# A change to a kernel

A Trainium2 kernel in raw Bass. Each change is traced through the code before it is run; then its result is given, and at the end why.

## The inputs

From the reference program:

~~~python
kernel_name = 'mk_adj_ffn_d2_adj_r2_599d93'
~~~

The reference program's inputs, by name, type and shape:

~~~text
x: float32 [64, 128, 128]
adj: int32 [128, 128]
L0_gnn_W: float32 [8, 128, 16]
L0_gnn_a_src: float32 [8, 16]
L0_gnn_a_dst: float32 [8, 16]
L0_gnn_beta_tilde: float32 []
L0_gnn_W_out: float32 [128, 128]
L0_ffn_W_fx: float32 [512, 128]
L0_ffn_b_fx: float32 [512]
L0_ffn_W_x: float32 [512, 128]
L0_ffn_b_x: float32 [512]
L0_ffn_W_slice: float32 [64, 64]
L0_ffn_b_slice: float32 [64]
L0_ffn_temperature: float32 [1, 8, 1, 1]
L0_ffn_hy_in_w: float32 [1168, 512]
L0_ffn_hy_conv_w: float32 [640, 3]
L0_ffn_hy_conv_b: float32 [640]
L0_ffn_hy_dt_bias: float32 [8]
L0_ffn_hy_A_log: float32 [8]
L0_ffn_hy_D: float32 [8]
L0_ffn_hy_fcD_w: float32 [8, 512]
L0_ffn_hy_norm_w: float32 [512]
L0_ffn_hy_out_w: float32 [512, 512]
L0_ffn_out_w: float32 [128, 512]
L0_ffn_out_b: float32 [128]
L1_gnn_W: float32 [128, 128]
L1_gnn_a: float32 [256, 1]
L1_ffn_router_w: float32 [8, 128]
L1_ffn_w1: float32 [8, 341, 128]
L1_ffn_w2: float32 [8, 128, 341]
L1_ffn_w3: float32 [8, 341, 128]
~~~

## The kernel

This version passes the check below. Parts that the changes do not touch are left out, as marked.

~~~python
from contextlib import ExitStack
import concourse.bass as bass
from concourse import mybir
F32 = mybir.dt.float32
BF16 = mybir.dt.bfloat16
I32 = mybir.dt.int32
ALU = mybir.AluOpType
ACT = mybir.ActivationFunctionType
AX = mybir.AxisListType
ds = bass.ds
P = 128
H0, DH = 8, 16
HF, PF = 8, 64
G = 64
NS = 64
DI = HF * PF
CD = DI + 2 * NS
KC = DI // P
# ... lines 19 to 22 left out
def wait(eng, sem, n):
    if isinstance(n, int) and n <= 0:
        return
    eng.wait_ge(sem, n)
def pipelined(eng, total, unroll, stages):
    last = max(lag for lag, _ in stages)
# ... lines 29 to 42 left out
def build(nc, io, out, stop=99, start=0):
# ... lines 44 to 46 left out
    with ExitStack() as root:
# ... lines 48 to 63 left out
        IDF = tile(root, "IDF", [P, P])
        IDB = tile(root, "IDB", [P, P], BF16)
        PS = root.enter_context(nc.psum_tensor("PS", [P, 8, 512], F32))
        def bank(k, n=512, parts=P, col=0):
            return PS[0:parts, k, col:col + n]
# ... lines 69 to 72 left out
        C = dict(nc=nc, io=io, sem=sem, tile=tile, X=X, X3=X3, ST=ST, MU=MU, RS=RS, LT6=LT6, IDF=IDF, IDB=IDB,
# ... lines 74 to 90 left out
def load_x(C, s_const, s_x):
    nc, io, X, B, sem = C["nc"], C["io"], C["X"], C["B"], C["sem"]
    CH = 8
    with nc.Block() as block:
        @block.sync
        def _(sp):
            sp.dma_start(C["IDF"][:, :], io["c_id"]).then_inc(s_const, 16)
# ... lines 98 to 143 left out
def project(C, tag, ctx, wcols, load, VS):
    nc, B, NQ, sem, tile, PS = C["nc"], C["B"], C["NQ"], C["sem"], C["tile"], C["PS"]
# ... lines 146 to 150 left out
    with nc.Block() as block:
# ... lines 152 to 175 left out
        def _(pe):
            def trans(q, r):
                pe.wait_ge(s_xn, q + 1)
                wait(pe, s_xnT, q - 1)
                for j in range(4):
                    last = pe.transpose(PS[:, r % 2, j * P:(j + 1) * P], xn[:, r % 2, j, :], C["IDF"][:, :])
# ... lines 182 to 192 left out
def factors(C, tag, ctx, S, Dd, NH, cf, bf, KT):
    nc, B, NQ, sem, tile, PS = C["nc"], C["B"], C["NQ"], C["sem"], C["tile"], C["PS"]
# ... lines 195 to 208 left out
    with nc.Block() as block:
        @block.vector
        def _(dve):
# ... lines 212 to 218 left out
            for c in range(nch):
                dve.tensor_scalar(diag[0:w, c * w:(c + 1) * w], C["IDF"][0:w, 0:w], dmax[0:w, c:c + 1], None, ALU.mult)
# ... lines 221 to 251 left out
        def _(pe):
            pe.wait_ge(s_c, 1)
            for c in range(nch):
                last = pe.transpose(PS[0:w, 0, c * P:(c + 1) * P], dc[:, c * w:(c + 1) * w], C["IDF"][:, :])
# ... lines 256 to 265 left out
def gnn0(C):
    nc, io, B, NQ, sem, tile, PS = C["nc"], C["io"], C["B"], C["NQ"], C["sem"], C["tile"], C["PS"]
    IDF = C["IDF"]
    WC = P + 2 * H0
    with ExitStack() as ctx:
# ... lines 271 to 287 left out
        class Load:
# ... lines 289 to 301 left out
            def vector(self, dve):
# ... lines 303 to 310 left out
                dve.sem_inc(self.s_wz, 1)
        project(C, "a_", ctx, WC, Load(), VS)
        with nc.Block() as block:
# ... lines 314 to 342 left out
            def _(pe):
                pe.wait_ge(s_m3, 1)
                pe.transpose(PS[:, 0, 0:P], lb[:, :], IDF[:, :]).then_inc(s_mt, 1)
        with ExitStack() as c2:
            factors(C, "a_", c2, V3[:, :, P:P + H0], V3[:, :, P + H0:P + 2 * H0], H0, cf[:, :], bf[:, :], KT)
        with ExitStack() as c2:
# ... lines 349 to 360 left out
            with nc.Block() as block:
                @block.gpsimd
                def _(pool):
                    pool.memset(VX[:, :, :], 0.0)
                    pool.drain()
                    def values(b, r):
# ... lines 367 to 369 left out
                        pool.tensor_tensor(vx[:, :, 0:DH],
                                           VS[:, ds(b * WC, P)].rearrange("p (h f) -> p h f", f=DH),
                                           bb.unsqueeze(2).broadcast_to([P, H0, DH]), ALU.mult)
# ... lines 373 to 375 left out
                        pool.tensor_tensor(CV[:, r % 2, :].rearrange("p (h w) -> p h w", w=W32), vx[:, 0:HS, :],
                                           cc.unsqueeze(2).broadcast_to([P, HS, W32]), ALU.mult).then_inc(s_vx, 1)
                    def edges(b, r):
                        pool.wait_ge(s_ra, b + 1)
                        pt = PT[:, r % 2, 0:HS * P].rearrange("p (h i) -> p h i", i=P)
                        pool.tensor_tensor(pt, pt, MT[:, :].unsqueeze(1).broadcast_to([P, HS, P]),
# ... lines 382 to 384 left out
                def _(pe):
                    def spread(b, r):
                        wait(pe, s_pt, b - 1)
                        wait(pe, s_ra, b - 1)
                        col = (b - r) * (P // 4)
                        for h in range(H0):
                            o = PS[:, 2 * (r % 2) + h // 4, (h % 4) * P:(h % 4 + 1) * P]
                            k = (r * H0 + h) * P
                            last = pe.matmul(o, sel[0:96, k:k + P], KT[0:96, ds(col, P)], start=True, stop=True)
# ... lines 394 to 408 left out
                    def turn(b, r):
                        pe.wait_ge(s_ac, b + 1)
                        wait(pe, s_hn, b)
                        for k in range(2):
                            last = pe.transpose(PS[:, 5, k * P:(k + 1) * P], AV[:, r % 2, k * P:(k + 1) * P], IDF[:, :])
                        last.then_inc(s_bk, 1)
                    def trans(b, r):
                        pe.wait_ge(s_hn, b + 1)
                        wait(pe, s_hc, b)
                        pe.transpose(PS[:, 6, 0:P], hn[:, r % 2, :], IDF[:, :]).then_inc(s_ht, 1)
# ... lines 419 to 424 left out
                def _(dve):
# ... lines 426 to 435 left out
                    def norm(b, r):
# ... lines 437 to 441 left out
                        dve.tensor_tensor(hn[:, r % 2, :].rearrange("p (h f) -> p h f", f=DH), o[:, :, 0:DH],
                                          rec[:, r % 2, :].unsqueeze(2).broadcast_to([P, H0, DH]),
# ... lines 444 to 470 left out
def ffn0(C):
    nc, io, B, sem, tile, PS = C["nc"], C["io"], C["B"], C["sem"], C["tile"], C["PS"]
    IDF, IDB = C["IDF"], C["IDB"]
    NG = B // GB
    NW2 = 18
    NT = GB // 2
    N = GB * G
    with ExitStack() as ctx:
# ... lines 479 to 510 left out
        with ExitStack() as c2, nc.Block() as block:
# ... lines 512 to 549 left out
            def _(pe):
                pe.wait_ge(s_w, 96)
                for h in range(HF):
                    pe.matmul(PS[:, 0, h * G:(h + 1) * G], WxR[:, h * P:(h + 1) * P], WsT[:, :], start=True, stop=True)
                for h in range(HF):
# ... lines 555 to 557 left out
            def _(dve):
# ... lines 559 to 568 left out
                def by_head(ap, parts):
                    return ap.unsqueeze(2).broadcast_to([parts, HF, G])
# ... lines 571 to 573 left out
                dve.tensor_tensor(r3, PS[0:1, 1, :].rearrange("p (h g) -> p h g", g=G),
                                  bsl[:, :].unsqueeze(1).broadcast_to([1, HF, G]), ALU.add)
# ... lines 576 to 617 left out
        nm = T("nm", [P, HF], BF16)
        mT = T("mT", [8, P], BF16)
        E = T("E", [P, DI])
        Z = T("Z", [P, HF])
        rZ = T("rZ", [P, HF])
# ... lines 623 to 638 left out
        xd = T("xd", [P, NT * 8])
# ... lines 640 to 644 left out
        Wl = T("Wl", [P, N])
        Wu = T("Wu", [P, N])
        XX = T("XX", [P, 3, N])
# ... lines 648 to 650 left out
        (s_xn, s_tr, s_xnT, s_lg, s_nm, s_mt, s_mT, s_lm, s_E, s_sw, s_T, s_swt, s_swT, s_Tn, s_Tt, s_TT, s_rt, s_R,
         s_st, s_sth, s_stl, s_z, s_tz, s_zs, s_u, s_c0, s_c1, s_tc, s_cx, s_dt, s_v, s_sp, s_dv, s_Rf, s_seg, s_Dec,
         s_cb, s_CB, s_W, s_Wp, s_xt, s_xd, s_xq, s_xs, s_XX, s_Y, s_yg, s_ygh, s_ygl, s_ygd, s_sq, s_sqs, s_ss, s_ms, s_sd, s_R8, s_ot,
         s_otT, s_U, s_UU, s_UV, s_o, s_X, s_null) = (sem("b2_" + x) for x in
                      ("xn tr xnT lg nm mt mT lm E sw T swt swT Tn Tt TT rt R st sth stl z tz zs u c0 c1 tc cx dt v sp "
                       "dv Rf seg Dec cb CB W Wp xt xd xq xs XX Y yg ygh ygl ygd sq sqs ss ms sd R8 ot otT U UU UV o X null").split())
# ... lines 657 to 674 left out
        with nc.Block() as block:
            @block.tensor
            def _(pe):
                def front(g, k, par):
                    j, p = k // 4, k % 4
                    b = g * GB + j
                    if p == 0 and j < GB:
                        pe.wait_ge(s_xn, b + 1)
                        wait(pe, s_mT, b)
                        pe.transpose(PS[:, 4, 0:P], xn[:, j % 2, 0:P], IDF[:, :]).then_inc(s_tr, 1)
                    if p == 1:
# ... lines 686 to 690 left out
                        if j >= 1:
# ... lines 692 to 699 left out
                            for c in range(KC):
                                last = pe.transpose(PS[:, 7, c * P:(c + 1) * P], sw[:, (j - 1) % 2, c * P:(c + 1) * P],
                                                    IDF[:, :])
# ... lines 703 to 707 left out
                    if p == 3:
                        if j < GB:
                            pe.wait_ge(s_mT, b + 1)
                            pe.matmul(PS[:, 5, :], mT[:, :], SELH[:, :], start=False, stop=True,
                                      skip_group_check=True).then_inc(s_lm, 1)
                        if j >= 1:
                            wait(pe, s_Tn, b)
                            wait(pe, s_swT, b)
                            for c in range(KC):
                                last = pe.transpose(PS[:, 7, c * P:(c + 1) * P], Tn[:, c * P:(c + 1) * P], IDF[:, :])
                            last.then_inc(s_Tt, 1)
                def back(g, par, more):
                    pts = [0]
                    def point():
                        if more and pts[0] < POINTS:
                            front(g + 1, pts[0], 1 - par)
                        pts[0] += 1
                    def split3(o, wh_, wl_, xh_, xl_, s, n=KC, arrive=None):
                        for k in range(n):
                            if arrive is not None:
                                pe.wait_ge(s_stl, arrive + k + 1)
                            pe.matmul(o, wh_(k), xh_(k), start=(k == 0), stop=False)
                            pe.matmul(o, wh_(k), xl_(k), start=False, stop=False)
                            last = pe.matmul(o, wl_(k), xh_(k), start=False, stop=(k == n - 1))
                        if s is not None:
                            last.then_inc(s, 1)
                        return last
                    wait(pe, s_X, g * GB)
                    pe.sem_inc(s_null, 1)
                    pe.transpose(PS[0:32, 2, 0:64], RT[0:64, :], IDF[0:64, 0:64])
                    pe.transpose(PS[0:32, 3, 0:64], RT[64:128, :], IDF[64:128, 64:128]).then_inc(s_rt, 1)
                    wait(pe, s_TT, g * GB + GB)
                    wait(pe, s_UU, g * GB)
                    wait(pe, s_UV, g * GB)
                    def tokens(c):
                        for h2 in range(2):
                            h = 2 * c + h2
                            pe.matmul(PS[64 * h2:64 * h2 + 64, c, :], WfxT[:, h * 64:h * 64 + 64],
                                      TT[:, :, h * G:(h + 1) * G], start=True, stop=False)
                    def bias(c):
                        pe.matmul(PS[:, c, :], BFX[:, c * P:(c + 1) * P], R[:, :], start=False,
                                  stop=True).then_inc(s_st, 1)
                    tokens(0)
                    tokens(1)
                    pe.wait_ge(s_R, g + 1)
                    bias(0)
                    bias(1)
                    point()
                    for c in (2, 3):
                        tokens(c)
                        bias(c)
                    point()
                    for m in range(9):
                        if 4 <= m < 8:
                            wait(pe, s_zs, g * 4 + m - 3)
                        elif m == 8:
                            pe.wait_ge(s_c1, g * 5 + 1)
                        split3(PS[:, m % 4, :], lambda k: winh[:, k, m * P:(m + 1) * P],
                               lambda k: winl[:, k, m * P:(m + 1) * P], lambda k: sth[:, k, :],
                               lambda k: stl[:, k, :], s_z if m < 4 else s_u, arrive=g * 4 if m == 0 else None)
                        point()
                    pe.wait_ge(s_c1, g * 5 + 2)
                    for t in range(NT):
                        q = slice(t * P, (t + 1) * P)
                        last = split3(PS[:, 1, t * 16:(t + 1) * 16], lambda k: sth[:, k, q], lambda k: stl[:, k, q],
                                      lambda k: winh[:, k, 1152:1168], lambda k: winl[:, k, 1152:1168], None)
                    last.then_inc(s_dt, 1)
                    point()
                    pe.wait_ge(s_c1, g * 5 + 3)
                    for k in range(KC):
                        pe.wait_ge(s_cx, g * 5 + k + 1)
                        last = pe.matmul(PS[0:8, 2, :], fcT[:, k * 8:(k + 1) * 8], cx[:, k, :],
                                         start=(k == 0), stop=(k == KC - 1))
                    last.then_inc(s_xq, 1)
                    pe.wait_ge(s_cx, g * 5 + 5)
                    pe.sem_inc(s_null, 1)
                    for j in range(GB):
                        last = pe.matmul(PS[64 * (j % 2):64 * (j % 2) + 64, 3, (j // 2) * G:(j // 2 + 1) * G],
                                         cB[:, 0, j * G:(j + 1) * G], cB[:, 1, j * G:(j + 1) * G], start=True, stop=True)
                    last.then_inc(s_cb, 1)
                    point()
                    pe.wait_ge(s_xs, g + 1)
                    pe.sem_inc(s_null, 1)
                    for t in range(NT):
                        last = pe.transpose(PS[:, 2, t * 8:(t + 1) * 8], xdh[:, t * P:(t + 1) * P], IDF[0:8, 0:8])
                    last.then_inc(s_xd, 1)
                    for t in range(NT):
                        n = g * NT + t
                        pe.wait_ge(s_Rf, n * 2 + 1)
                        wait(pe, s_Dec, n)
# ... lines 798 to 828 stand in the diff
                    pe.wait_ge(s_ygl, g * (NT - 1) + NT - 1)
                    pe.wait_ge(s_ygd, g + 1)
                    for i in range(KC):
                        m = (i + 1) % KC
                        if i == 2:
                            pe.wait_ge(s_sqs, g * NT + NT)
                            for w in range(-1, GB):
                                lo, hi = max(w, 0), min(w + 2, GB)
                                q = slice(64 * (lo - w), 64 * (hi - w))
                                last = pe.matmul(PS[q, 0, w + 1:w + 2], sq[:, 0, lo * G:hi * G], ON1[:, :],
                                                 start=True, stop=True)
                            last.then_inc(s_ss, 1)
                        if m == 0:
                            pe.wait_ge(s_ms, g + 1)
                        split3(PS[:, m, :], lambda k: whoh[:, k, m * P:(m + 1) * P],
# ... lines 844 to 857 stand in the diff
                                                     WoT2[q, c * P:(c + 1) * P], start=True, stop=True)
                            last.then_inc(s_U, 1)
                            point()
                        if j >= 1:
                            b = g * GB + j - 1
                            pe.wait_ge(s_UU, b + 1)
                            pe.wait_ge(s_UV, b + 1)
                            wait(pe, s_X, b - 1)
                            o = PS[:, 2 + (j - 1) % 2, 0:P]
                            pe.matmul(o, ONB[:, :], OBP[:, :], start=True, stop=False)
                            for c in range(KC):
                                last = pe.matmul(o, swT[:, par, j - 1, c * P:(c + 1) * P],
                                                 UU[:, (j - 1) % 2, c * P:(c + 1) * P], start=False, stop=(c == KC - 1))
                            last.then_inc(s_o, 1)
                    assert pts[0] >= POINTS
                groups(pe, front, back)
            @block.vector
            def _(dve):
                dve.memset(xn[:, :, P:P + 1], 1.0)
                dve.memset(CBl[:, :, :], 0.0)
                dve.memset(CBu[:, :, :], 0.0)
                dve.drain()
                def norm(g, j):
                    b = g * GB + j
                    wait(dve, s_T, b - 1)
                    normalise(C, dve, xn[:, j % 2, 0:P], b).then_inc(s_xn, 1)
                def front(g, k, par):
                    j, p = k // 4, k % 4
                    b = g * GB + j
                    if p == 0:
                        if j == 0:
                            norm(g, 0)
                        if j >= 1:
                            i = (j - 1) % 2
                            wait(dve, s_E, b)
                            e3 = E[:, :].rearrange("p (h g) -> p h g", g=G)
                            dve.tensor_reduce(Z[:, :], e3, AX.X, ALU.add)
                            dve.drain()
                            dve.reciprocal(rZ[:, :], Z[:, :])
                            dve.drain()
                            wait(dve, s_swt, b - 2)
                            dve.tensor_tensor(sw[:, i, :].rearrange("p (h g) -> p h g", g=G), e3,
                                              rZ[:, :].unsqueeze(2).broadcast_to([P, HF, G]), ALU.mult).then_inc(s_sw, 1)
                    if p == 1 and j < GB:
                        dve.wait_ge(s_lg, b + 1)
                        wait(dve, s_mt, b)
                        dve.tensor_reduce(nm[:, :], PS[:, 5, :].rearrange("p (h g) -> p h g", g=G),
                                          AX.X, ALU.max, negate=True).then_inc(s_nm, 1)
                    if p == 2 and j >= 1:
                        wait(dve, s_T, b)
                        t3 = PS[:, 6, 0:387].rearrange("p (c n) -> p c n", n=129)
                        dve.tensor_copy(sn[:, 0:3], t3[:, :, P])
                        dve.tensor_copy(sn[:, 3:4], PS[:, 4, 256 + P:257 + P])
                        dve.drain()
                        dve.tensor_scalar(rs[:, :], sn[:, :], 1e-5, None, ALU.add)
                        dve.drain()
                        dve.reciprocal(rs[:, :], rs[:, :])
                        dve.drain()
                        wait(dve, s_Tt, b - 1)
                        dve.tensor_tensor(Tn[:, 0:384].rearrange("p (c n) -> p c n", n=P), t3[:, :, 0:P],
                                          rs[:, 0:3].unsqueeze(2).broadcast_to([P, 3, P]), ALU.mult)
                        dve.tensor_scalar(Tn[:, 384:512], PS[:, 4, 256:256 + P], rs[:, 3:4], None, ALU.mult)
                        if j == 1:
                            wait(dve, s_rt, g)
                        dve.tensor_tensor(RT[:, (j - 1) * KC:j * KC], sn[:, :], rs[:, :], ALU.mult)
                        dve.drain().then_inc(s_Tn, 1)
                    if p == 3 and j < GB - 1:
                        norm(g, j + 1)
                def back(g, par, more):
                    pts = [0]
                    def point():
                        if more and pts[0] < POINTS:
                            front(g + 1, pts[0], 1 - par)
                        pts[0] += 1
                    dve.wait_ge(s_rt, g + 1)
                    wait(dve, s_st, g * 4)
                    for h2 in range(2):
                        last = dve.tensor_tensor(R[32 * h2:32 * h2 + 32, :].rearrange("p (b g) -> p b g", g=G),
                                                 PS[0:32, 2 + h2, 0:G].unsqueeze(1).broadcast_to([32, GB, G]),
                                                 Rm[:, :].unsqueeze(2).broadcast_to([32, GB, G]), ALU.mult)
                    last.then_inc(s_R, 1)
                    def token_low(c):
                        dve.wait_ge(s_sth, g * 4 + c + 1)
                        dve.tensor_tensor(stl[:, c, :], PS[:, c, :], sth[:, c, :], ALU.subtract).then_inc(s_stl, 1)
                    point()
                    token_low(0)
                    token_low(1)
                    token_low(2)
                    token_low(3)
                    point()
                    def gate(m):
                        dve.wait_ge(s_tz, g * 4 + m + 1)
                        dve.scalar_tensor_tensor(zs[:, m, :], tn[:, m % 2, :], 1.0, PS[:, m, :], ALU.add, ALU.mult)\
                           .then_inc(s_zs, 1)
                    def taps(m):
                        dve.wait_ge(s_c0, g * 5 + m + 1)
                        u = PS[:, m % 4, :].rearrange("p (b l) -> p b l", l=G)
                        dst = (cx[:, m, :] if m < KC else Dec[:, :]).rearrange("p (b l) -> p b l", l=G)
                        dve.scalar_tensor_tensor(dst[:, :, 1:], u[:, :, 0:G - 1], cw[:, 3 * m + 1:3 * m + 2],
                                                 dst[:, :, 1:], ALU.mult, ALU.add)
                        dve.drain()
                        dve.scalar_tensor_tensor(dst[:, :, 2:], u[:, :, 0:G - 2], cw[:, 3 * m:3 * m + 1],
                                                 dst[:, :, 2:], ALU.mult, ALU.add)
                        dve.drain().then_inc(s_c1, 1)
                    def silu(m):
                        dve.wait_ge(s_tc, g * 5 + m + 1)
                        if m < KC:
                            dve.scalar_tensor_tensor(cx[:, m, :], tn[:, m % 2, :], 1.0, cx[:, m, :], ALU.add, ALU.mult)\
                               .then_inc(s_cx, 1)
                        else:
                            for i in range(2):
                                q = slice(64 * i, 64 * i + 64)
                                last = dve.scalar_tensor_tensor(cB[:, i, :], tn[q, m % 2, :], 1.0, Dec[q, :],
                                                                ALU.add, ALU.mult)
                            dve.drain().then_inc(s_cx, 1)
                    for m in range(4):
                        point()
                        gate(m)
                    for m in range(5):
                        point()
                        taps(m)
                        if m >= 1:
                            silu(m - 1)
                    dve.wait_ge(s_dt, g + 1)
                    wait(dve, s_Rf, g * NT * 2)
                    v, e, l = dv[:, 0, :], dv[:, 1, :], dv[:, 2, :]
                    v3 = v.rearrange("p (t h) -> p t h", h=16)
                    dve.tensor_tensor(v3, PS[:, 1, 0:NT * 16].rearrange("p (t h) -> p t h", h=16),
                                      dtb[:, :].unsqueeze(1).broadcast_to([P, NT, 16]), ALU.add)
                    dve.drain().then_inc(s_v, 1)
                    dve.scalar_tensor_tensor(e, v, -1.0, v, ALU.mult, ALU.max)
                    dve.drain().then_inc(s_dv, 1)
                    silu(4)
                    dve.wait_ge(s_sp, g + 1)
                    dve.scalar_tensor_tensor(v, v, 0.0, l, ALU.max, ALU.add)
                    dve.drain()
                    dve.tensor_tensor(dtA[:, :].rearrange("p (t h) -> p t h", h=16), v3,
                                      nA[:, :].unsqueeze(1).broadcast_to([P, NT, 16]), ALU.mult)
                    dve.drain().then_inc(s_dv, 1)
                    point()
                    dve.wait_ge(s_xd, g + 1)
                    dve.tensor_tensor(xd[:, :].rearrange("p (t h) -> p t h", h=8),
                                      PS[:, 2, 0:NT * 8].rearrange("p (t h) -> p t h", h=8),
                                      Dp[:, :].unsqueeze(1).broadcast_to([P, NT, 8]), ALU.add)
                    dve.wait_ge(s_cb, g + 1)
                    wait(dve, s_Wp, g * NT)
                    cbp = PS[:, 3, 0:NT * G].rearrange("p (t l) -> p t l", l=G)
                    dve.tensor_tensor(CBl[:, :, 1:], cbp[:, :, 0:G - 1],
                                      LTM[:, 1:].unsqueeze(1).broadcast_to([P, NT, G - 1]), ALU.mult)
                    dve.tensor_tensor(CBu[:, :, 0:G - 1], cbp[:, :, 1:],
                                      UTM[:, 0:G - 1].unsqueeze(1).broadcast_to([P, NT, G - 1]), ALU.mult)
                    dve.drain().then_inc(s_CB, 1)
                    point()
                    for t in range(NT):
                        n = g * NT + t
# ... lines 1013 to 1023 stand in the diff
                                          CBl[:, t, :].unsqueeze(1).broadcast_to([P, 8, G]), ALU.mult).then_inc(s_W, 1)
                        point()
                        point()
                        for r in range(2):
                            dve.wait_ge(s_Y, n * 2 + r + 1)
                            z4 = zs[:, :, (2 * t + r) * G:(2 * t + r + 1) * G]
                            dve.tensor_tensor(z4, PS[:, 2 + r, 0:256].rearrange("p (c l) -> p c l", l=G), z4,
                                              ALU.mult).then_inc(s_yg, 1)
                        point()
                        if t == NT - 1:
                            dve.wait_ge(s_ygh, n + 1)
                            dve.tensor_tensor(pair_cols(ygl, t), pair_cols(zs, t), pair_cols(ygh, t),
                                              ALU.subtract).then_inc(s_ygd, 1)
                        point()
                    point()
                    point()
                    dve.wait_ge(s_ss, g + 1)
                    wait(dve, s_UU, g * GB)
                    for h2 in range(2):
                        q = slice(64 * h2, 64 * h2 + 64)
                        dve.tensor_scalar(R8[q, :], PS[q, 0, 1 - h2:1 - h2 + GB], 1.0 / DI, 1e-5, ALU.mult, ALU.add)
                    dve.drain().then_inc(s_ms, 1)
                    point()
                    dve.wait_ge(s_sd, g + 1)
                    dve.reciprocal(R8[:, :], R8[:, :])
                    dve.drain().then_inc(s_R8, 1)
                    point()
                    for j in range(GB + 1):
                        if j < GB:
                            b = g * GB + j
                            dve.wait_ge(s_U, b + 1)
                            wait(dve, s_o, b - 1)
                            dve.tensor_scalar(UU[64:128, j % 2, :], PS[64:128, 1, :], R8[64:128, j:j + 1],
                                              None, ALU.mult).then_inc(s_UV, 1)
                            point()
                        if j >= 1:
                            b = g * GB + j - 1
                            dve.wait_ge(s_o, b + 1)
                            dve.tensor_tensor(C["xs"](b), PS[:, 2 + (j - 1) % 2, 0:P], C["xs"](b), ALU.add).then_inc(s_X, 1)
                            dve.drain()
                            dve.bn_stats(C["ST"][:, ds(b * 6, 6)], C["xs"](b))
                groups(dve, front, back)
            @block.gpsimd
            def _(pool):
                def ranges(n, t):
                    wait(pool, s_seg, n)
                    for d, M in enumerate((LTM, UTM)):
                        pool.tensor_tensor(
                            Rf[:, d, :].rearrange("p (h l) -> p h l", l=G),
                            dtA[:, t * 16 + 8 * d:t * 16 + 8 * d + 8].unsqueeze(2).broadcast_to([P, 8, G]),
                            M[:, :].unsqueeze(1).broadcast_to([P, 8, G]), ALU.mult).then_inc(s_Rf, 1)
                def back(g):
                    pool.wait_ge(s_dv, g * 2 + 2)
                    ranges(g * NT, 0)
                    for t in range(NT):
                        n = g * NT + t
                        if t == 0:
                            pool.wait_ge(s_CB, g + 1)
                        pool.wait_ge(s_Dec, n + 1)
                        wait(pool, s_Y, n * 2)
                        pool.tensor_tensor(Wu[:, :].rearrange("p (h l) -> p h l", l=G),
                                           Dec[:, :].rearrange("p (h l) -> p h l", l=G),
                                           CBu[:, t, :].unsqueeze(1).broadcast_to([P, 8, G]), ALU.mult).then_inc(s_Wp, 1)
                        if t < NT - 1:
                            ranges(n + 1, t + 1)
                        if t >= 1:
                            low(n - 1, t - 1)
                    low(g * NT + NT - 1, NT - 1)
                def low(n, t):
                    if t < NT - 1:
                        pool.wait_ge(s_ygh, n + 1)
                        pool.tensor_tensor(pair_cols(ygl, t), pair_cols(zs, t), pair_cols(ygh, t),
                                           ALU.subtract).then_inc(s_ygl, 1)
                    pool.wait_ge(s_sq, n + 1)
                    s4 = pair_cols(sq, t)
                    pool.tensor_tensor(s4[:, 0:2, :], s4[:, 0:2, :], s4[:, 2:4, :], ALU.add)
                    pool.drain()
                    pool.tensor_tensor(s4[:, 0, :], s4[:, 0, :], s4[:, 1, :], ALU.add).then_inc(s_sqs, 1)
                back(0)
                if NG > 1:
# ... lines 1104 to 1106 left out
            def _(act):
# ... lines 1108 to 1133 left out
                def back(g, par, more):
# ... lines 1135 to 1153 left out
                    def tap(m):
# ... lines 1155 to 1157 left out
                        else:
                            wait(act, s_W, g * NT)
                            wait(act, s_Wp, g * NT)
# ... lines 1161 to 1184 left out
                    for t in range(NT):
                        n = g * NT + t
                        act.wait_ge(s_seg, n + 1)
                        wait(act, s_W, n)
                        wait(act, s_Wp, n)
# ... lines 1190 to 1198 left out
                    for i in range(KC):
# ... lines 1200 to 1206 left out
                        act.copy(otT[:, m, :], PS[:, m, :]).then_inc(s_otT, 1)
# ... lines 1208 to 1229 left out
def gnn1(C):
    nc, io, B, NQ, sem, tile, PS = C["nc"], C["io"], C["B"], C["NQ"], C["sem"], C["tile"], C["PS"]
    IDF = C["IDF"]
    WC = P + 2
    with ExitStack() as ctx:
# ... lines 1235 to 1249 left out
        class Load:
# ... lines 1251 to 1271 left out
            def vector(self, dve):
# ... lines 1273 to 1279 left out
                dve.sem_inc(self.s_wz, 1)
# ... lines 1281 to 1284 left out
        with nc.Block() as block:
            @block.tensor
            def _(pe):
                pe.transpose(PS[:, 0, 0:P], mf[:, :], IDF[:, :]).then_inc(s_mt, 1)
# ... lines 1289 to 1294 left out
        with ExitStack() as c2:
# ... lines 1296 to 1310 left out
            with nc.Block() as block:
                @block.gpsimd
                def _(pool):
                    def values(q, r):
# ... lines 1315 to 1318 left out
                        pool.tensor_tensor(vx[:, :, 0:P], v[:, :, 0:P], bb.unsqueeze(2).broadcast_to([P, 4, P]),
# ... lines 1320 to 1329 left out
                def _(pe):
# ... lines 1331 to 1345 left out
                    def turn(q, r):
                        pe.wait_ge(s_xb, q + 1)
                        wait(pe, s_xc, q)
                        for j in range(4):
                            last = pe.transpose(PS[:, 6, j * P:(j + 1) * P], XB[:, r % 2, j, :], IDF[:, :])
# ... lines 1351 to 1408 left out
def moe(C, out):
    nc, io, B, sem, tile, PS = C["nc"], C["io"], C["B"], C["sem"], C["tile"], C["PS"]
    IDF = C["IDF"]
    NTG = B // 4
    with ExitStack() as ctx:
# ... lines 1414 to 1416 left out
        with ExitStack() as c2:
# ... lines 1418 to 1425 left out
            with nc.Block() as block:
                @block.vector
                def _(dve):
                    def by(a):
                        return a[:, :].unsqueeze(2).broadcast_to([P, B, E8])
# ... lines 1431 to 1433 left out
                    r8b = r8[:, :].unsqueeze(1).broadcast_to([P, B, E8])
# ... lines 1435 to 1439 left out
                    dve.tensor_tensor(S, by(C["MU"]), cs[:, :].unsqueeze(1).broadcast_to([P, B, E8]), ALU.mult)
# ... lines 1441 to 1456 left out
                    for k, m in enumerate((m1, m2)):
# ... lines 1458 to 1475 left out
                    for k, m in enumerate((m1, m2)):
# ... lines 1477 to 1507 left out
        with nc.Block() as block:
            @block.tensor
            def _(pe):
                def prep(g):
                    pe.wait_ge(s_xn, g * 4 + 4)
                    wait(pe, s_xl, g)
                    for j in range(4):
                        last = pe.transpose(PS[:, 7, j * P:(j + 1) * P], xn[:, j, :], IDF[:, :])
# ... lines 1516 to 1655 left out
def host_inputs(a):
# ... lines 1657 to 1680 left out
    for h2 in range(2):
        for ch in range(4):
            bfm[h2, :, ch, ch, h2, :] = 1.0
# ... lines 1684 to 1723 left out
~~~

## The check

Each version is built for the chip and then run in the instruction-level simulator with its race detector on. The run must end, and the outputs must be finite and agree with the reference within bounds. A version can fail by a data race, a semaphore race, a deadlock, NaN or inf, wrong values, a read of memory that it has not written, or a refusal by the build. The simulator fills memory that was never written with NaN and refuses most reads of bytes that still belong to an earlier tile.

## Change 1, to the kernel above

~~~diff
--- before.py
+++ after.py
@@ -798,31 +798,33 @@
                         pe.matmul(PS[:, 0, :], UF[:, :], Rf[:, 0, :], start=True, stop=False)
                         pe.wait_ge(s_Rf, n * 2 + 2)
                         pe.matmul(PS[:, 0, :], UB[:, :], Rf[:, 1, :], start=False, stop=True).then_inc(s_seg, 1)
-                        wait(pe, s_XX, n)
+                        wait(pe, s_XX, n * 3)
                         pe.wait_ge(s_v, g + 1)
                         for c in range(KC):
                             last = pe.transpose(PS[:, 1, c * P:(c + 1) * P], cx[:, c, t * P:(t + 1) * P], IDF[:, :])
                         last.then_inc(s_xt, 1)
                         point()
-                        pe.wait_ge(s_XX, n + 1)
-                        pe.wait_ge(s_W, n + 1)
-                        pe.wait_ge(s_Wp, n + 1)
                         if t == 0:
                             pe.wait_ge(s_CB, g + 1)
                         for r in range(2):
                             wait(pe, s_yg, (n - 1) * 2 + r + 1)
                             q = slice(64 * r, 64 * r + 64)
+                            pe.wait_ge(s_XX, n * 3 + 1)
                             for c in range(KC):
-                                col = c * G
-                                pe.matmul(PS[:, 2 + r, col:col + G], XX[q, 2, c * P:(c + 1) * P],
-                                          IDF[q, 64 * r:64 * r + 64], start=True, stop=False)
-                                for h2 in range(2):
-                                    h = 2 * c + h2
-                                    o = PS[64 * h2:64 * h2 + 64, 2 + r, col:col + G]
-                                    pe.matmul(o, XX[q, 0, h * 64:(h + 1) * 64], Wl[q, h * G:(h + 1) * G],
-                                              start=False, stop=False)
-                                    last = pe.matmul(o, XX[q, 1, h * 64:(h + 1) * 64], Wu[q, h * G:(h + 1) * G],
-                                                     start=False, stop=True)
+                                pe.matmul(PS[:, 2 + r, c * G:(c + 1) * G], XX[q, 2, c * P:(c + 1) * P],
+                                          IDF[q, 64 * r:64 * r + 64], start=(c == 0), stop=False,
+                                          skip_group_check=True)
+                            if r == 0:
+                                pe.wait_ge(s_XX, n * 3 + 3)
+                                pe.wait_ge(s_W, n + 1)
+                                pe.wait_ge(s_Wp, n + 1)
+                                pe.sem_inc(s_null, 1)
+                            for h in range(HF):
+                                h2 = h % 2
+                                o = PS[64 * h2:64 * h2 + 64, 2 + r, (h // 2) * G:(h // 2 + 1) * G]
+                                for d, Wd in enumerate((Wl, Wu)):
+                                    last = pe.matmul(o, XX[q, d, h * 64:(h + 1) * 64], Wd[q, h * G:(h + 1) * G],
+                                                     start=False, stop=(d == 1), skip_group_check=True)
                             last.then_inc(s_Y, 1)
                             point()
                         point()
@@ -844,14 +846,18 @@
                                lambda k: whol[:, k, m * P:(m + 1) * P], lambda k: ygh[:, k, :],
                                lambda k: ygl[:, k, :], s_ot)
                         point()
-                    pe.wait_ge(s_otT, g * 4 + 4)
                     for j in range(GB + 1):
                         if j < GB:
                             b = g * GB + j
                             wait(pe, s_UU, b)
                             wait(pe, s_UV, b)
+                            if j == 0:
+                                pe.wait_ge(s_otT, g * 4 + 3)
                             pe.sem_inc(s_null, 1)
-                            for c in range(KC):
+                            for c in (1, 2, 3, 0):
+                                if j == 0 and c == 0:
+                                    pe.wait_ge(s_otT, g * 4 + 4)
+                                    pe.sem_inc(s_null, 1)
                                 for h2 in range(2):
                                     q = slice(64 * h2, 64 * h2 + 64)
                                     last = pe.matmul(PS[q, h2, c * P:(c + 1) * P], otT[q, c, j * G:(j + 1) * G],
@@ -1013,11 +1019,10 @@
                         dve.wait_ge(s_xt, n + 1)
                         wait(dve, s_Y, n * 2)
                         x3 = PS[:, 1, :].rearrange("p (h c) -> p h c", c=64)
-                        for i, s in enumerate((v[:, t * 16:t * 16 + 8], v[:, t * 16 + 8:t * 16 + 16],
-                                               xd[:, t * 8:t * 8 + 8])):
-                            last = dve.tensor_tensor(XX[:, i, :].rearrange("p (h c) -> p h c", c=64), x3,
-                                                     s.unsqueeze(2).broadcast_to([P, 8, 64]), ALU.mult)
-                        last.then_inc(s_XX, 1)
+                        for i, s in ((2, xd[:, t * 8:t * 8 + 8]), (0, v[:, t * 16:t * 16 + 8]),
+                                     (1, v[:, t * 16 + 8:t * 16 + 16])):
+                            dve.tensor_tensor(XX[:, i, :].rearrange("p (h c) -> p h c", c=64), x3,
+                                              s.unsqueeze(2).broadcast_to([P, 8, 64]), ALU.mult).then_inc(s_XX, 1)
                         dve.wait_ge(s_Dec, n + 1)
                         dve.tensor_tensor(Wl[:, :].rearrange("p (h l) -> p h l", l=G),
                                           Dec[:, :].rearrange("p (h l) -> p h l", l=G),
~~~

### Trace

**Step 1. Hunks in order.**
- PE, chunk loop: the wait before the `cx` transposes into bank 1 goes from `n` to `n * 3`. The waits on `s_XX`, `s_W` and `s_Wp` at the head of the Y part are removed. Each r now waits for `s_XX` at `n * 3 + 1`. The four XX[2] matmuls into bank 2+r come first, with start only at c=0. At r=0 come waits for `s_XX` `n * 3 + 3`, `s_W` and `s_Wp`, and then 16 accumulating matmuls.
- PE, U part: `pe.wait_ge(s_otT, g * 4 + 4)` before the loop is removed. At j=0 there is a wait for `g * 4 + 3`, c runs 1, 2, 3, 0, and the wait for 4 stands before c=0. Touched: otT, banks 0 and 1.
- DVE: the XX slices are written in the order 2, 0, 1, and each raises `s_XX`.

**Step 2. Counts on `s_XX`.** DVE now adds 3 per chunk. For n=0 the values are 1 (slice 2), 2 (slice 0) and 3 (slice 1). For n=1 they are 4, 5, 6. PE at n=0 skips `wait(pe, s_XX, 0)`, waits for 1 before reading XX[2], and for 3 before XX[0] and XX[1]. At n=1 it waits for 3 before overwriting bank 1, which means all three DVE reads of bank 1 for chunk 0 are complete. In group g the count continues, because n = g*NT + t. All increments come from VectorE, whose queue is strict FIFO, so each value has one meaning. The printed lines hold no other waiter on `s_XX`; the left-out ACT lines cannot be checked for one.

**Step 3. Is XX overwritten while PE still reads it?** DVE keeps `wait(dve, s_Y, n * 2)`. `s_Y` rises on the last matmul of each r, and the Trainium skill's TensorE page states that matmuls complete in program order. At n=1 DVE waits for 2, after both r of chunk 0. The new slice order does not matter to that wait.

**Step 4. Accumulation bits in bank 2+r.** At c=0, `start=(c == 0)` writes `PS[:, 2 + r, 0:64]` on all 128 partitions, so the bits of the whole bank are cleared in all four quadrants and those of columns 0:64 are set. c=1 writes 64:128 without start; the bits there are clear, so it overwrites and sets them. c=2 and c=3 do likewise up to 256. Then h=0, d=0 writes partitions 0:64, columns 0:64, where bits are set, so it adds. h=1 adds on partitions 64:128. h=7 adds at columns 192:256. Every column gets the D term plus two terms, as in the old order. No other start in that bank falls in between within this code; `point()` comes after `s_Y`. The sums are right.

**Step 5. Do the moved waits leave bank 2 or 3 open?** Bank 2 at t=0 was last read by the DVE op that makes `xd`. XX[2] follows it on the same queue, and the wait for `n * 3 + 1` comes after. Bank 3 at t=0 was read for CBl and CBu, and `pe.wait_ge(s_CB, g + 1)` stays ahead. At later t, `wait(pe, s_yg, (n - 1) * 2 + r + 1)` covers the readers: at n=1, r=0 it waits for 1, r=1 for 2. Row tiles: r=0 uses rows 0:64 and bank 2, r=1 rows 64:128 and bank 3, so one bank sees one row tile here.

**Step 6. Wl and Wu.** The first read of either comes after the `s_W` and `s_Wp` waits at r=0; at r=1 those values still hold. The XX[2] matmuls take only XX and IDF. Nothing opens here.

**Step 7. U part, operands.** Before it, `m = (i + 1) % KC` gives products in banks 1, 2, 3, 0. ACT runs `act.copy(otT[:, m, :], PS[:, m, :]).then_inc(s_otT, 1)` per i. The line choosing m on ACT is left out; following PE's order, count g*4+3 means otT slices 1, 2, 3 are written, and +4 adds slice 0. The reads `otT[q, c, ...]` for c=1, 2, 3 after 3 and c=0 after 4 then match their producer. On the read side the split is sound.

**Step 8. U part, destination.** Which banks do those early matmuls write? The output is `PS[q, h2, c * P:(c + 1) * P]`. At g=0, j=0, c=1, h2=0 this is partitions 0:64 of bank 0, columns 128:256. Bank 0 holds the `split3` result for m=0, which is the fourth product. Its reader is ACT's copy of `PS[:, 0, :]` over all 512 columns, whose completion makes `s_otT` 4. PE has waited only for 3. Can anything else order the pair?
- `wait(pe, s_UU, b)` and `wait(pe, s_UV, b)` at b=0 are skipped; at b = g*GB they concern the previous group.
- `s_ms` was waited before the m=0 product was written, so it cannot follow its copy.
- `pe.sem_inc(s_null, 1)` waits for nothing on ACT.
- `point()` after the last i may run `front(g + 1, ...)`, but only with more true; in the last group it does nothing.

So in the last group at least, the write to bank 0 and the ACT read of bank 0 have no order between them. The removed wait for `g * 4 + 4` was what held PE back.

**Step 9. Does it occur in practice?** PE issues the 12 matmuls of m=0 while ACT copies bank 3. Once that copy is done, the count is 3, and PE goes straight from the last m=0 matmul to U. ACT's copy of bank 0 can begin only when `s_ot` for that product arrives, the same moment. The matmul at c=1 therefore lands during or before the copy: both a write over values not yet read and the TensorE-write against ScalarE-read meeting in one bank × quadrant that the PSUM page describes as a collision. If ACT used another order of m, bank 0 or 1 would still need its own copy finished, and no wait would be stronger.

**Step 10. Bank 1 and later j.** Bank 1 was copied first, so h2=1 is safe under that order. For j of 1 or more, `s_otT` is already at 4 and the waits on `s_UU` and `s_UV` for the previous U hold. Only j=0 is exposed.

**Step 11. Weighing.** The Y part and the tripled count hold on the printed lines, and no wait lacks its increments, so no deadlock is expected. Wrong otT slice 0 values could follow, but the unordered pair on bank 0 is met first by the race detector. The forecast is a data race between PE's U matmul at j=0, c=1, h2=0 and ACT's copy of bank 0.

Verdict before the run: it fails with a data race (chance of passing: 3 in 100).

### Result

The version failed with a data race.

~~~text
PsumBankConflict: PSUM bank conflict (core 0): Activation READ(PS) and the earlier PE WRITE(PS) both use PSUM bank 0, partitions 0-31, and nothing orders them: the earlier instruction is PE instruction #2397 and engine Activation is only synchronized with PE instructions through #2392.
Prior Instruction I-3006 :  PE Matmult out=[dt.float32@PS_set+384:[[4096, 64], [1, 128]]] in=[dt.float32@t_b_WoT2_set+384:[[512, 64], [1, 128]], dt.float32@t_b_cx_set+1536:[[2048, 64], [1, 64]]] start_tensor_calc=True stop_tensor_calc=True tile_size=(64, 64) tile_position=(0, 0) 
Current Instruction I-8316 : ACT TensorCopy wait:S[b2_ot]>=4 out=[dt.float32@t_b_cx_set:[[2048, 128], [1, 512]]] in=[dt.float32@PS_set:[[4096, 128], [1, 512]]]  update:S[b2_otT]++1
~~~

## Trying a fix

Step 8 found it: PE #2397, writing at PS+384 with `otT` at +1536 (c=3, h2=0), is unordered with ACT's fourth copy from bank 0 (`b2_ot` >= 4). Bank 1 alone is free at count 3, so its h2=1 matmuls can start early.

~~~diff
--- before.py
+++ after.py
@@ -855,9 +855,9 @@
                                 pe.wait_ge(s_otT, g * 4 + 3)
                             pe.sem_inc(s_null, 1)
-                            for c in (1, 2, 3, 0):
-                                if j == 0 and c == 0:
-                                    pe.wait_ge(s_otT, g * 4 + 4)
-                                    pe.sem_inc(s_null, 1)
-                                for h2 in range(2):
+                            for h2 in (1, 0):
+                                for c in (1, 2, 3, 0):
+                                    if j == 0 and h2 == 1 and c == 0:
+                                        pe.wait_ge(s_otT, g * 4 + 4)
+                                        pe.sem_inc(s_null, 1)
                                     q = slice(64 * h2, 64 * h2 + 64)
                                     last = pe.matmul(PS[q, h2, c * P:(c + 1) * P], otT[q, c, j * G:(j + 1) * G],
~~~

At j=0 only bank 1, copied first, is written after count 3. Count 4 precedes `otT` slice 0 and every write to bank 0. The eight products keep their destinations, and the last one still raises `s_U`. ACT's fourth copy needs only a product already issued, so a new deadlock is unlikely. The left-out ACT lines and a fault hidden in a later group are the remaining risks; both look small. Chance of passing: 90 in 100.

The patched version passed the check.

The pass confirms that the race is gone and that no second fault shows in this check; the patched version was not run on a chip. It cures the fault. Three of the six early products, those with h2=0, now wait for count 4. "Bank 1 alone is free" holds among the loop's two banks: banks 2 and 3 are copied by then too. "Copied first" rests on ACT's left-out order.

## Why change 1 failed

A wait on an operand's count protects a PSUM bank only if it also covers that bank's last reader. The rule comes from the message and the Trainium skill's PSUM page. Before the change, `pe.wait_ge(s_otT, g * 4 + 4)` ended all four copies before the loop. A chip would be harmed (not run): columns not yet copied can be replaced, and the meeting in one bank and quadrant raises `PSUM_COLLISION`.

The trace in hindsight. The forecast was right, and step 8 decided it by asking which bank the early matmuls write. Step 11 names "c=1, h2=0"; the message names the c=3, h2=0 write, in the same bank and under the same missing wait. One argument is wrong: step 9 extends the fault on the banks to any other ACT order, because "bank 0 or 1 would still need its own copy finished". Had ACT copied bank 2 or 3 last, a count of 3 would have covered banks 0 and 1. A race would still remain, but on `otT`: slice 2 or 3 would be read before count 4, while its copy could still be writing it. Steps 7 to 9 leaned on ACT's left-out order; the message settles that bank 0 is read after the fourth product. Step 10's finding that h2=1 is safe is what the repair uses. The patched version keeps the `s_XX` and accumulation rewrite, so the verdicts of steps 2 to 6 stand as far as the check goes.

To carry over. When a wait is split so that matmuls start as each input slice arrives, check also which PSUM bank each early matmul writes, and whether that count, or another wait, covers the last reader of that bank.
